# A change to a kernel

A Trainium2 kernel in Tile for eight cores. Each change is traced through the code before it is run; then its result is given, and at the end why.

## The reference

~~~python
import numpy as np
import jax
import jax.numpy as jnp
def _softmax(x, axis=-1):
    return jax.nn.softmax(x, axis=axis)
def _gelu(x):
    return jax.nn.gelu(x, approximate=True)
def _silu(x):
    return jax.nn.silu(x)
def _sigmoid(x):
    return jax.nn.sigmoid(x)
def _layernorm(x, axis=-1, eps=1e-05):
    m = jnp.mean(x, axis=axis, keepdims=True)
    v = jnp.var(x, axis=axis, keepdims=True)
    return (x - m) / jnp.sqrt(v + eps)
def _scatter_add(tgt, idx, src, axis=0):
    return tgt.at[idx].add(src)
def _segment_sum(src, seg, n):
    return jax.ops.segment_sum(src, seg, n)
kernel_name = 'mk_rec_standalone_d1_rec_r8_61f274'
def setup_float32(seed: int=0):
    np.random.seed(seed)
    _w = jnp.asarray
    def _rec_inputs():
        import jax
        import jax.numpy as jnp
        _rk = jax.random.key(0)
        r_x_emb = -0.000849101 + 1.0004 * jax.random.normal(jax.random.fold_in(_rk, 1), (512, 39, 16), jnp.float32)
        return r_x_emb
    r_x_emb = _rec_inputs()
    def _L0_rec_setup():
        import jax, jax.numpy as jnp
        import numpy as np
        NUM_FIELD = 39
        CIN_SIZE = [128, 128]
        EMBED_DIM = 16
        BATCH = 256
        key = jax.random.key(0)
        k1, k2, k3 = jax.random.split(key, 3)
        x_emb = jax.random.normal(k1, (BATCH, NUM_FIELD, EMBED_DIM), dtype=jnp.float32)
        W0 = jax.random.normal(k2, (CIN_SIZE[0], NUM_FIELD * NUM_FIELD), dtype=jnp.float32) * 0.02
        W1 = jax.random.normal(k3, (CIN_SIZE[1], CIN_SIZE[0] * NUM_FIELD), dtype=jnp.float32) * 0.02
        return {'x_emb': x_emb, 'W0': W0, 'W1': W1}
    _L0_rec_all = _L0_rec_setup()
    _L0_rec_in = {k: v for k, v in _L0_rec_all.items() if k in ('W0', 'W1')}
    del _L0_rec_all
    return {'r_x_emb': r_x_emb, 'L0_rec_W0': _L0_rec_in['W0'], 'L0_rec_W1': _L0_rec_in['W1']}
def reference_float32(r_x_emb, L0_rec_W0, L0_rec_W1):
    import jax
    import jax.numpy as jnp
    def _L0_rec_ref(x_emb, W0, W1):
        import jax, jax.numpy as jnp
        import numpy as np
        NUM_FIELD = 39
        CIN_SIZE = [128, 128]
        EMBED_DIM = 16
        BATCH = 256
        B, F, D = x_emb.shape
        x = x_emb
        outs = []
        for W in (W0, W1):
            last = x.shape[1]
            inter = (x[:, :, None, :] * x_emb[:, None, :, :]).reshape(B, last * F, D)
            x = jnp.einsum('bid,hi->bhd', inter, W)
            outs.append(x.sum(axis=-1))
        return jnp.concatenate(outs, axis=-1)
    y = _L0_rec_ref(r_x_emb, L0_rec_W0, L0_rec_W1)
    return y
_drawn_inputs = setup_float32
def setup_float32(seed=0):
    import zlib
    import numpy as np
    out = dict(_drawn_inputs(seed))
    spreads = {}
    factors = {}
    for name, (base, spread) in spreads.items():
        noise = np.random.default_rng([zlib.crc32(name.encode()), seed]).standard_normal(out[name].shape)
        drawn = base * np.exp(spread * noise) if base else spread * noise
        out[name] = jnp.asarray(drawn.astype(out[name].dtype))
    for name, factor in factors.items():
        out[name] = (out[name] * factor).astype(out[name].dtype)
    return out
def setup_inputs():
    return {k: jnp.asarray(v).astype(jnp.bfloat16) for k, v in setup_float32(0).items()}
def reference(**inputs):
    out = reference_float32(**{k: v.astype(jnp.float32) for k, v in inputs.items()})
    return jax.tree.map(lambda v: v.astype(jnp.bfloat16), out)
~~~

## The kernel

This version passes the check below.

~~~python
import ml_dtypes
import numpy as np
import concourse.bass as bass
from concourse import mybir
M8 = ("core_a", "core_b", "hbm")
F, D, H, BL = 39, 16, 128, 64
NT = 7
def input_shard_spec():
    return {"r_x_emb": (M8, None, None), "L0_rec_W1": (M8, None)}
T_SQ = (1, 2, 3, 4)
CC, CW = 10, 65
def _const_table():
    p = np.arange(128)
    mask = [
        ((p[:, None] // D) % n == np.arange(n)[None, :]).astype(np.float32) for n in (8, 2)
    ]
    corr = np.zeros((128, len(T_SQ), CW), np.float32)
    for k, t in enumerate(T_SQ):
        for r in range(117):
            i, sh = r % F, 3 * t + r // F
            corr[r, k, i] -= 0.5
            corr[r, k, (i + sh) % F] -= 0.5
    return np.concatenate(mask + [corr.reshape(128, -1)], axis=1).astype(ml_dtypes.bfloat16)
def kernel(tc, ins, outs):
    nc = tc.nc
    bf, f32 = mybir.dt.bfloat16, mybir.dt.float32
    mult, add = mybir.AluOpType.mult, mybir.AluOpType.add
    ACTF = mybir.ActivationFunctionType
    ET = mybir.EngineType
    x, w0, w1 = ins["r_x_emb"], ins["L0_rec_W0"], ins["L0_rec_W1"]
    out = outs[0]
    tab_np = _const_table()
    NCT = tab_np.shape[1]
    table = nc.inline_tensor(tab_np, name="ctable")
    with (
        tc.sbuf_pool(name="sb", bufs=1) as sb,
        tc.psum_pool(name="pacc", bufs=2) as pacc,
        tc.psum_pool(name="pb", bufs=5) as pb,
        tc.psum_pool(name="pm", bufs=1) as pm,
    ):
        xT = sb.tile([117, 512], bf, name="xT")
        A = [sb.tile([128, 512], bf, name=f"A{h}") for h in range(2)]
        Bd = {t: sb.tile([117, 512], bf, name=f"Bd{t}") for t in (5, 6)}
        ct = sb.tile([128, NCT], bf, name="ct")
        w0f = sb.tile([128, 58 * F], bf, name="w0f")
        w0T = sb.tile([117, NT, H], bf, name="w0T")
        w1s = sb.tile([128, 16 * F], bf, name="w1s")
        w1a = sb.tile([128, 8, 16 * F], bf, name="w1a")
        P = sb.tile([117, NT, BL * D], bf, name="P")
        xg = sb.tile([128, 8, 40], bf, name="xg")
        Xb2 = sb.tile([128, 5, 2, 40], bf, name="Xb2")
        Xb8 = sb.tile([128, 3, 8, 40], bf, name="Xb8")
        x1T = sb.tile([128, 8, H], bf, name="x1T")
        Gs = sb.tile([128, 40, BL], bf, name="Gs")
        opU = [sb.tile([64, H], f32, name=f"opU{k}") for k in range(3)]
        ob0 = [sb.tile([32, H], bf, name=f"ob0{h}") for h in range(2)]
        ob1 = [sb.tile([32, H], bf, name=f"ob1{h}") for h in range(2)]
        oall = sb.tile([64, 8, 2 * H], bf, name="oall")
        fence = sb.tile([1, 1], bf, name="fence")
        warm = sb.tile([128, 512], bf, name="warm")
        cyc = sb.tile([128, 58], bf, name="cyc")
        selB = sb.tile([128, 20, F], bf, name="selB")
        selS = sb.tile([128, 12, F], bf, name="selS")
        selA = sb.tile([117, 4, F], bf, name="selA")
        idt = sb.tile([128, 128], bf, name="idt")
        we2 = sb.tile([128, 19, 37], bf, name="we2")
        Dw = sb.tile([128, 21, F], bf, name="Dw")
        ident = idt[:]
        def free_ap(base, dims):
            return bass.AP(base.tensor, base.offset, [list(base.ap[0])] + dims)
        def sel(lo, hi, t):
            if t in T_SQ:
                return selS[lo:hi, 3 * t - 3 : 3 * t, :].rearrange("p r i -> p (r i)")
            n = 2 if t == 6 else 3
            return selB[lo:hi, 3 * t : 3 * t + n, :].rearrange("p r i -> p (r i)")
        ROWS = {0: (0, 64), 1: (64, 117)}
        xv = x[:, :, :].rearrange("b i d -> i b d")
        nc.sync.dma_start(out=xT[78:117, :].rearrange("i (b d) -> i b d", d=D), in_=xv[:, 0:32, :])
        for lo, hi in ((20 * F, F * F), (0, 20 * F)):
            nc.sync.dma_start(out=w0f[:, lo:hi], in_=w0[:, lo:hi])
        for lo, hi in ((0, F), (F, 59), (59, 2 * F), (2 * F, 3 * F)):
            nc.sync.dma_start(
                out=A[1][lo:hi, :].rearrange("i (b d) -> i b d", d=D),
                in_=xv[lo % F : lo % F + hi - lo, 32:64, :],
            )
        nc.sync.dma_start(
            out=w1s[:].rearrange("i (h j) -> i h j", j=F),
            in_=w1[:, :].rearrange("h (i j) -> i h j", j=F),
        )
        for lo, hi in ((0, 48), (48, 128)):
            nc.sync.dma_start(out=ct[lo:hi, :], in_=table[lo:hi, :])
        for lo, hi, f in ((0, F - 18, 18), (F - 18, F, 0)):
            nc.sync.dma_start(
                out=Bd[6][lo:hi, :].rearrange("i (b d) -> i b d", d=D), in_=xv[f : f + hi - lo, 32:64, :]
            )
        nc.sync.dma_start(out=Bd[6][F : 2 * F, :], in_=A[1][19 : 19 + F, :])
        nc.sync.dma_start(out=Bd[5][2 * F : 3 * F, :], in_=A[1][F + 17 : 2 * F + 17, :])
        with tc.manual_schedule(engines={ET.PE, ET.Activation, ET.DVE, ET.Pool}):
            nc.gpsimd.memset(cyc[:], 0.0)
            for lo, hi, k in ((0, F, 0), (0, F, -39), (64, 117, 14), (64, 117, -25)):
                nc.gpsimd.affine_select(
                    out=cyc[lo:hi, :], in_=cyc[lo:hi, :], compare_op=mybir.AluOpType.not_equal, fill=1.0,
                    base=k, pattern=[[1, 58]], channel_multiplier=-1,
                )
            nc.gpsimd.memset(cyc[64:78, :], 0.0)
            nc.gpsimd.memset(idt[:], 0.0)
            nc.gpsimd.affine_select(
                out=idt[:], in_=idt[:], compare_op=mybir.AluOpType.not_equal, fill=1.0,
                base=0, pattern=[[1, 128]], channel_multiplier=-1,
            )
            nc.vector.memset(warm[:], 0.0)
            nc.vector.memset(xT[0:78, :], 0.0)
            nc.vector.memset(Dw[:, 20, :], 0.0)
            nc.vector.memset(xg[:, :, F : F + 1], 1.0)
            nc.vector.tensor_copy(selA[:], free_ap(cyc[0:117, :], [[0, 4], [1, F]]))
            nc.vector.tensor_tensor(
                selS[:], free_ap(cyc[:, 3:], [[1, 12], [1, F]]), free_ap(cyc[:, :], [[0, 12], [1, F]]), op=add
            )
            nc.vector.tensor_copy(selB[:], free_ap(cyc[:, :], [[1, 20], [1, F]]))
            with tc.collective(
                replica_groups=[list(range(8))], shared_outs=[w1a[:], oall[:]], sems=3
            ) as cc:
                s_w1, s_a, s_b = cc.sems
                pw = pm.tile([128, 512], f32, name="pw", tag="m")
                pw1 = pacc.tile([128, 512], f32, name="pw1", tag="acc")
                def dummy(n, cols, dst=pw, lo=0, hi=128):
                    for _ in range(n):
                        nc.tensor.matmul(
                            dst[:, 0:cols], warm[lo:hi, 0:128], warm[lo:hi, 0:cols], start=True, stop=True
                        )
                def mk_B(t, h, rt, pool=pb, tag="b"):
                    m = 78 if t == 6 else 117
                    ps = pool.tile([128, 512], f32, name="psB", tag=tag)
                    lo, hi = ROWS[rt]
                    nc.tensor.matmul(ps[0:m, :], sel(lo, hi, t), A[h][lo:hi, :], start=True, stop=True)
                    return ps
                def prod(ps, t, h):
                    m = 78 if t == 6 else 117
                    dst = P[0:m, t, h * 512 : h * 512 + 512]
                    if t in T_SQ:
                        nc.scalar.activation(dst, ps[0:m, :], ACTF.Square, scale=0.5**0.5)
                    else:
                        nc.vector.tensor_tensor(dst, ps[0:m, :], A[h][0:m, :], op=mult)
                def mk_x1(t, h, acc, first=False, last=False, gs=range(4)):
                    m = 78 if t == 6 else 117
                    n = 4 // len(acc)
                    for g in gs:
                        nc.tensor.matmul(
                            acc[g // n][:, (g % n) * H : (g % n) * H + H],
                            P[0:m, t, h * 512 + g * 128 : h * 512 + g * 128 + 128],
                            w0T[0:m, t, :],
                            start=(first and g % n == 0),
                            stop=last,
                            skip_group_check=True,
                        )
                def mk_xg():
                    for g in range(8):
                        nc.tensor.matmul(
                            px[:, g * F : g * F + F], A[g // 4][64:117, (g % 4) * 128 : (g % 4) * 128 + 128],
                            idt[64:117, 78:117], start=(g == 0), stop=True, skip_group_check=True,
                        )
                def mk_Xbd(dst, g0, ng, c0, n):
                    nc.gpsimd.tensor_tensor(
                        dst[:],
                        free_ap(xg[:, g0 : g0 + ng, :], [[40, ng], [0, n], [1, 40]]),
                        free_ap(ct[:, c0:], [[0, ng], [1, n], [0, 40]]),
                        op=mult,
                    )
                def mk_G(gs, Xb, n, pools=(pb,) * 4, banks=None):
                    nr, w = 8 // n, 16 * n
                    pss = banks or [
                        pl.tile([128, 512], f32, name="psG", tag="b" if pl is pb else "m") for pl in pools[:nr]
                    ]
                    for k, g in enumerate(gs):
                        for rt in range(nr):
                            rows = slice(w * rt, w * rt + w)
                            nc.tensor.matmul(
                                pss[rt][:, k * 40 * n : (k + 1) * 40 * n],
                                x1T[rows, g, :],
                                Xb[rows, g if g < 5 else g - 5, :, :].rearrange("p b j -> p (b j)"),
                                start=True,
                                stop=True,
                            )
                    return pss
                def mk_Gc(g, pss, nb, c):
                    for ps, b0, b1 in ((pss[0], 0, nb), (pss[1], nb, 8)):
                        nc.tensor.matmul(
                            ps[32 * c : 32 * c + 32, 0 : 40 * (b1 - b0)], x1T[:, g, 32 * c : 32 * c + 32],
                            Xb8[:, g - 5, b0:b1, :].rearrange("p b j -> p (b j)"),
                            start=True, stop=True, tile_position=(0, 32 * c),
                        )
                def ev_Gc(g, pss, nb):
                    for eng, ps, b0, b1 in ((nc.scalar.copy, pss[0], 0, nb), (nc.vector.tensor_copy, pss[1], nb, 8)):
                        eng(
                            Gs[:, :, 8 * g + b0 : 8 * g + b1].rearrange("p j b -> p b j"),
                            ps[:, 0 : 40 * (b1 - b0)].rearrange("p (b j) -> p b j", j=40),
                        )
                def ev_G(pss, gs, n, rts=None):
                    nr, ng = len(pss), len(gs)
                    for rt in rts or range(nr):
                        src = pss[rt][:, 0 : ng * n * 40].rearrange("p (g b j) -> p g b j", g=ng, j=40)
                        dst = (
                            Gs[:, :, 8 * gs[0] : 8 * gs[0] + 8 * ng]
                            .rearrange("p j (g r b) -> p g r b j", g=ng, r=nr)[:, :, rt, :, :]
                        )
                        if rt % 2 == 0:
                            nc.scalar.copy(dst, src)
                        else:
                            nc.vector.tensor_copy(dst, src)
                dummy(28, 20)
                for _ in range(2):
                    dummy(1, 512, pw, 0, 64)
                    dummy(1, 512, pw1, 64, 128)
                psA = [pacc.tile([128, 512], f32, name="psA", tag="acc") for _ in range(2)]
                selA128 = selA[:].rearrange("p r i -> p (r i)")[64:117, 0:128]
                for q in range(2):
                    nc.tensor.matmul(
                        psA[q][:, 0:256], selA128, xT[64:117, q * 256 : q * 256 + 256], start=True, stop=True
                    )
                nc.scalar.copy(A[0][:, 0:256], psA[0][:, 0:256])
                nc.vector.tensor_copy(A[0][:, 256:512], psA[1][:, 0:256])
                b12 = []
                for t in (1, 2):
                    dummy(1, 512, pw, 0, 64)
                    for q in range(2):
                        ps = pb.tile([128, 512], f32, name="psB", tag="b")
                        nc.tensor.matmul(
                            ps[0:117, 0:256], sel(64, 117, t), xT[64:117, q * 256 : q * 256 + 256],
                            start=True, stop=True,
                        )
                        b12.append((t, q, ps))
                w0v = w0f[:, 0 : F * F].rearrange("p (a b) -> p a b", a=F)
                nc.gpsimd.tensor_copy(we2[:, :, 0:18], w0v[:, 20:39, 21:39])
                SR = 9
                def rect(eng, lo, hi):
                    eng.tensor_tensor(
                        Dw[:, lo:hi, 0:20],
                        free_ap(w0f[:, lo:], [[1, hi - lo], [40, 20]]),
                        free_ap(w0f[:, F * lo :], [[F, hi - lo], [40, 20]]),
                        op=add,
                    )
                rect(nc.gpsimd, SR, 20)
                nc.gpsimd.tensor_copy(Dw[:, 0, :], w0f[:, 0 : F * F : F + 1])
                for t, q, ps in b12:
                    nc.scalar.activation(
                        P[0:117, t, 256 * q : 256 * q + 256], ps[0:117, 0:256], ACTF.Square, scale=0.5**0.5
                    )
                nc.vector.tensor_copy(we2[:, :, 18:37], w0v[:, 20:39, 0:19])
                nc.vector.tensor_copy(
                    w0f[:, F * F :].rearrange("p (a b) -> p a b", a=19)[:, :, 20:39], w0v[:, 0:19, 20:39]
                )
                rect(nc.vector, 1, SR)
                b3 = mk_B(3, 0, 1)
                b0 = mk_B(0, 0, 0)
                prod(b3, 3, 0)
                b4 = mk_B(4, 0, 1)
                b5 = mk_B(5, 0, 0)
                prod(b4, 4, 0)
                nc.vector.tensor_tensor(
                    Dw[:, 1:20, 20:39],
                    free_ap(we2[:, :, :].rearrange("p a b -> p (a b)"), [[1, 19], [38, 19]]),
                    free_ap(w0f[:, 800 + F :], [[F, 19], [40, 19]]),
                    op=add,
                )
                prod(b0, 0, 0)
                prod(b5, 5, 0)
                pw0 = pacc.tile([117, 6, 64], bf, name="pw0", tag="acc")
                px = pm.tile([128, 512], f32, name="px", tag="m")
                pwx = px[0:117, 320:512].bitcast(bf).rearrange("p (t h) -> p t h", t=6)
                Dwf = Dw[:].rearrange("p s i -> p (s i)")
                for t in range(1, NT):
                    for q, dst in enumerate((pw0[:], pwx)):
                        rows = slice(64 * q, 64 * q + 64)
                        nc.tensor.transpose(
                            dst[:, t - 1, :], Dwf[rows, 117 * t : 117 * t + 117], idt[rows, rows]
                        )
                b6 = mk_B(6, 0, 1)
                b1 = mk_B(1, 1, 0)
                nc.scalar.copy(w0T[:, 1:NT, 0:64], pw0[:])
                for r in range(2):
                    nc.gpsimd.dma_start(out=Bd[5][r * F : r * F + F, :], in_=A[1][15 + r : 15 + r + F, :])
                prod(b6, 6, 0)
                mk_xg()
                for lo in (1, 4):
                    nc.scalar.copy(w0T[:, lo : lo + 3, 64:128], pwx[:, lo - 1 : lo + 2, :])
                b0 = mk_B(0, 1, 0)
                b2 = mk_B(2, 1, 1)
                nc.vector.tensor_copy(xg[:, :, 0:F], px[:, 0 : 8 * F].rearrange("p (g j) -> p g j", j=F))
                prod(b0, 0, 1)
                b4 = mk_B(4, 1, 1, pacc, "acc")
                b3 = mk_B(3, 1, 0)
                prod(b4, 4, 1)
                prod(b1, 1, 1)
                nc.gpsimd.tensor_copy(fence[:], w0T[0:1, 1, 64:65])
                cc.remote_dma_broadcast_einops(w1a[:], w1s[:], remote_sem=s_w1, repeat="R p f -> S p R f")
                cc.wait_inc(s_w1, 16, acquire=[w1a[:]])
                acc0 = [pacc.tile([128, 512], f32, name="acc0", tag="acc")]
                mk_x1(1, 0, acc0, first=True)
                for t in (2, 3):
                    mk_x1(t, 0, acc0)
                mk_x1(4, 0, acc0, gs=range(2))
                nc.tensor.matmul(px[:, 384:512], Dwf[:, 0:128], ident, start=True, stop=False, skip_group_check=True)
                for k, t in enumerate(T_SQ):
                    nc.tensor.matmul(
                        px[0:CW, 384:512], ct[0:117, CC + CW * k : CC + CW * k + CW], w0T[:, t, :],
                        start=False, stop=(t == T_SQ[-1]), skip_group_check=True,
                    )
                prod(b2, 2, 1)
                prod(b3, 3, 1)
                mk_Xbd(Xb2, 0, 5, 8, 2)
                mk_Xbd(Xb8, 5, 3, 0, 8)
                nc.vector.tensor_copy(w0T[:, 0, :], px[0:117, 384:512])
                prod(Bd[6], 6, 1)
                for lo in (512, 768):
                    nc.vector.tensor_tensor(
                        P[:, 5, lo : lo + 256], Bd[5][:, lo - 512 : lo - 256], A[1][0:117, lo - 512 : lo - 256], op=mult
                    )
                mk_x1(4, 0, acc0, gs=range(2, 4))
                for t in (5, 6):
                    mk_x1(t, 0, acc0)
                mk_x1(0, 0, acc0, last=True)
                nc.scalar.copy(x1T[:, 0:4, :], acc0[0][:].rearrange("p (g h) -> p g h", g=4))
                acc1 = [
                    pacc.tile([128, 512], f32, name="acc1", tag="acc"),
                    pm.tile([128, 512], f32, name="acc2", tag="m"),
                    pacc.tile([128, 512], f32, name="acc3", tag="acc"),
                ]
                ORDER = (1, 0, 2, 4, 6, 3, 5)
                def x1_group(g, ks=range(NT)):
                    for k in ks:
                        mk_x1(ORDER[k], 1, acc1, first=(k == 0), last=(k == 6), gs=(g,))
                x1_group(0, range(5))
                x1_group(1, range(2))
                x1_group(0, range(5, NT))
                x1_group(1, range(2, NT))
                nc.vector.tensor_copy(x1T[:, 4, :], acc1[0][:, 0:H])
                nc.scalar.copy(x1T[:, 5, :], acc1[1][:, 0:H])
                acc1.append(pacc.tile([128, 512], f32, name="acc4", tag="acc"))
                gh0 = mk_G(range(5), Xb2, 2)
                ev_G(gh0, range(5), 2)
                x1_group(2)
                nc.scalar.copy(x1T[:, 6, :], acc1[2][:, 0:H])
                ps7 = [acc1[3], pb.tile([128, 512], f32, name="acc5", tag="b")]
                for q in range(2):
                    for k in range(NT):
                        m = 78 if ORDER[k] == 6 else 117
                        nc.tensor.matmul(
                            ps7[q][:, 0:64], P[0:m, ORDER[k], 896:1024], w0T[0:m, ORDER[k], 64 * q : 64 * q + 64],
                            start=(k == 0), stop=(k == NT - 1),
                        )
                    nc.scalar.copy(x1T[:, 7, 64 * q : 64 * q + 64], ps7[q][:, 0:64])
                g5 = [pm.tile([128, 512], f32, name="psG", tag="m"), pb.tile([128, 512], f32, name="psG", tag="b")]
                g6, g7 = [[pb.tile([128, 512], f32, name="psG", tag="b") for _ in range(2)] for _ in range(2)]
                for g, pss in ((5, g5), (6, g6)):
                    for c in range(4):
                        mk_Gc(g, pss, 5, c)
                    ev_Gc(g, pss, 5)
                wv = w1a[:].rearrange("i r (h j) -> i (r h) j", j=F)
                QS = (64, 60)
                NU = ((18, 20), (17, 16))
                lowA = pacc.tile([64, 512], f32, name="po0", tag="acc")
                upA = pacc.tile([128, 512], f32, name="po1", tag="acc")
                pf = [pb.tile([128, 512], f32, name="pf0", tag="b")]
                lowB = [
                    pm.tile([64, 512], f32, name="po2", tag="m"),
                    pb.tile([64, 512], f32, name="po4", tag="b"),
                ]
                upB = [
                    pb.tile([128, 512], f32, name="po3", tag="b"),
                    pb.tile([128, 512], f32, name="po5", tag="b"),
                ]
                pf.append(pb.tile([128, 512], f32, name="pf1", tag="b"))
                def po(h, upper, q):
                    return (upB[q] if upper else lowB[q]) if h else (upA if upper else lowA)
                def mk_out0(h):
                    nc.tensor.matmul(pf[h][64 + 32 * h : 96 + 32 * h, 0:H], Gs[:, F, 32 * h : 32 * h + 32], ident,
                                     start=True, stop=True, tile_position=(0, 64 + 32 * h))
                def cols(h, q):
                    return (QS[h], H) if q else (0, QS[h])
                def mk_out(h, q, j):
                    nu = NU[h][q]
                    upper = int(j < nu)
                    c, (lo, hi) = 2 * upper + q, cols(h, q)
                    nc.tensor.matmul(
                        po(h, upper, q)[32 * c : 32 * c + 32, 0 : hi - lo],
                        Gs[:, j, 32 * h : 32 * h + 32], wv[:, lo:hi, j],
                        start=j in (0, nu), stop=j in (nu - 1, F - 1), tile_position=(0, 32 * c),
                    )
                def up_half(h, q, k):
                    lo, hi = cols(h, q)
                    n = 64 if h == 0 else 32
                    nc.scalar.copy(
                        opU[k][32 * q : 32 * q + n, 0 : hi - lo], po(h, 1, q)[64 + 32 * q : 64 + 32 * q + n, 0 : hi - lo]
                    )
                def add_half(h, q, k):
                    lo, hi = cols(h, q)
                    rows = slice(32 * q, 32 * q + 32)
                    nc.vector.tensor_tensor(
                        ob1[h][:, lo:hi], po(h, 0, q)[rows, 0 : hi - lo], opU[k][rows, 0 : hi - lo], op=add
                    )
                def send(dst, src, sem):
                    cc.remote_dma_broadcast_einops(dst, src, remote_sem=sem, repeat="R p f -> S p R f")
                streams = []
                for upper in range(2):
                    for q in range(2):
                        items = []
                        for h in range(2):
                            n = cols(h, q)[1] - cols(h, q)[0]
                            js = range(NU[h][q]) if upper else range(NU[h][q], F)
                            items += [(h, n, (mk_out, h, q, j)) for j in js]
                            if upper and h == 0:
                                items.insert(len(items) - (0 if q else 8), (q, H, (mk_out0, q)))
                        items.insert(1, (0, 320, (mk_Gc, 7, g7, 4, 2 * upper + q)))
                        streams.append(items)
                GATE = 25.6 * 64
                order = []
                for c, items in enumerate(streams):
                    at = 0
                    for h, n, op in items:
                        at = max(at, GATE * h)
                        order.append((at, len(order), op))
                        at += n
                left = 4
                for _, _, (f, *a) in sorted(order, key=lambda o: o[:2]):
                    f(*a)
                    if f is mk_Gc:
                        left -= 1
                        if left == 0:
                            ev_Gc(7, g7, 4)
                for h in range(2):
                    nc.scalar.copy(ob0[h][:], pf[h][64 + 32 * h : 96 + 32 * h, 0:H])
                    if h == 0:
                        up_half(0, 0, 0)
                        send(oall[0:32, :, 0:H], ob0[0][:], s_a)
                        for q in range(2):
                            add_half(0, q, 0)
                        send(oall[0:32, :, H:], ob1[0][:], s_a)
                    else:
                        send(oall[32:64, :, 0:H], ob0[1][:], s_b)
                for q in range(2):
                    up_half(1, q, 1 + q)
                for q in range(2):
                    lo, hi = cols(1, q)
                    add_half(1, q, 1 + q)
                    send(oall[32:64, :, H + lo : H + hi], ob1[1][:, lo:hi], s_b)
                cc.wait_inc(s_a, 32, acquire=[oall[0:32]])
                cc.wait_inc(s_b, 48, acquire=[oall[32:64]])
        ov = out[:, :].rearrange("(r k b) f -> k b r f", r=8, k=2)
        for h in range(2):
            nc.sync.dma_start(out=ov[h], in_=oall[32 * h : 32 * h + 32])
~~~

## The check

Each version is built for the chip and then run in the instruction-level simulator with its race detector on. The run must end, and the outputs must be finite and agree with the reference within bounds. A version can fail by a data race, a semaphore race, a deadlock, NaN or inf, wrong values, a read of memory that it has not written, or a refusal by the build. The simulator fills memory that was never written with NaN and refuses most reads of bytes that still belong to an earlier tile. Tile gives a tile its slot at its first write; tiles of one tag take their slots in the order in which the code first writes them, while other ready work may be reordered; a deadlock over slots is found when the kernel is built. The race detector takes semaphore waits and drains, with what follows from them, as order. Queue order serves between TensorE's matmuls and transposes, except in the row-tile case below; on another engine it does not order a compute instruction's write after an earlier compute instruction's read, whatever the distance. It also counts as data races, when nothing orders them, two engines on one PSUM bank and 32-partition quadrant, reads included; two matmuls from different row tiles of one tiling mode into one bank and quadrant; and two Pool instructions in which different Q7 cores both read or both write the same 16 partitions, the cores being counted from each operand's start partition. A wait on an engine's compute instruction covers its earlier compute instructions. Most reads of SBUF or PSUM bytes last written under another tensor's name are refused, padding included.

## Change 1, to the kernel above

~~~diff
--- before.py
+++ after.py
@@ -156,8 +156,8 @@
                 def mk_xg():
                     for g in range(8):
                         nc.tensor.matmul(
-                            px[:, g * F : g * F + F], A[g // 4][64:117, (g % 4) * 128 : (g % 4) * 128 + 128],
-                            idt[64:117, 78:117], start=(g == 0), stop=True, skip_group_check=True,
+                            px[:, g * F : g * F + F], A[g // 4][0:F, (g % 4) * 128 : (g % 4) * 128 + 128],
+                            idt[0:F, 0:F], start=(g == 0), stop=True, skip_group_check=True,
                         )
                 def mk_Xbd(dst, g0, ng, c0, n):
                     nc.gpsimd.tensor_tensor(
@@ -254,6 +254,8 @@
                 b0 = mk_B(0, 0, 0)
                 prod(b3, 3, 0)
                 b4 = mk_B(4, 0, 1)
+                px = pm.tile([128, 512], f32, name="px", tag="m")
+                mk_xg()
                 b5 = mk_B(5, 0, 0)
                 prod(b4, 4, 0)
                 nc.vector.tensor_tensor(
@@ -265,24 +267,22 @@
                 prod(b0, 0, 0)
                 prod(b5, 5, 0)
                 pw0 = pacc.tile([117, 6, 64], bf, name="pw0", tag="acc")
-                px = pm.tile([128, 512], f32, name="px", tag="m")
                 pwx = px[0:117, 320:512].bitcast(bf).rearrange("p (t h) -> p t h", t=6)
                 Dwf = Dw[:].rearrange("p s i -> p (s i)")
-                for t in range(1, NT):
-                    for q, dst in enumerate((pw0[:], pwx)):
+                for q, dst in ((1, pwx), (0, pw0[:])):
+                    for t in range(1, NT):
                         rows = slice(64 * q, 64 * q + 64)
                         nc.tensor.transpose(
                             dst[:, t - 1, :], Dwf[rows, 117 * t : 117 * t + 117], idt[rows, rows]
                         )
                 b6 = mk_B(6, 0, 1)
                 b1 = mk_B(1, 1, 0)
+                nc.scalar.copy(w0T[:, 1:3, 64:128], pwx[:, 0:2, :])
                 nc.scalar.copy(w0T[:, 1:NT, 0:64], pw0[:])
                 for r in range(2):
                     nc.gpsimd.dma_start(out=Bd[5][r * F : r * F + F, :], in_=A[1][15 + r : 15 + r + F, :])
                 prod(b6, 6, 0)
-                mk_xg()
-                for lo in (1, 4):
-                    nc.scalar.copy(w0T[:, lo : lo + 3, 64:128], pwx[:, lo - 1 : lo + 2, :])
+                nc.scalar.copy(w0T[:, 3:NT, 64:128], pwx[:, 2:, :])
                 b0 = mk_B(0, 1, 0)
                 b2 = mk_B(2, 1, 1)
                 nc.vector.tensor_copy(xg[:, :, 0:F], px[:, 0 : 8 * F].rearrange("p (g j) -> p g j", j=F))
@@ -291,7 +291,7 @@
                 b3 = mk_B(3, 1, 0)
                 prod(b4, 4, 1)
                 prod(b1, 1, 1)
-                nc.gpsimd.tensor_copy(fence[:], w0T[0:1, 1, 64:65])
+                nc.gpsimd.tensor_copy(fence[:], w0T[0:1, 3, 64:65])
                 cc.remote_dma_broadcast_einops(w1a[:], w1s[:], remote_sem=s_w1, repeat="R p f -> S p R f")
                 cc.wait_inc(s_w1, 16, acquire=[w1a[:]])
                 acc0 = [pacc.tile([128, 512], f32, name="acc0", tag="acc")]
@@ -310,8 +310,11 @@
                 mk_Xbd(Xb2, 0, 5, 8, 2)
                 mk_Xbd(Xb8, 5, 3, 0, 8)
                 nc.vector.tensor_copy(w0T[:, 0, :], px[0:117, 384:512])
-                prod(Bd[6], 6, 1)
                 for lo in (512, 768):
+                    nc.vector.tensor_tensor(
+                        P[0:78, 6, lo : lo + 256], Bd[6][0:78, lo - 512 : lo - 256], A[1][0:78, lo - 512 : lo - 256],
+                        op=mult,
+                    )
                     nc.vector.tensor_tensor(
                         P[:, 5, lo : lo + 256], Bd[5][:, lo - 512 : lo - 256], A[1][0:117, lo - 512 : lo - 256], op=mult
                     )
~~~

### Trace

1. The hunks, in order.
 - `mk_xg`: the stationary operand moves from `A[..][64:117, ..]` to `A[..][0:F, ..]`, and the moving operand from `idt[64:117, 78:117]` to `idt[0:F, 0:F]`. The output stays `px[:, g*39 : g*39+39]`.
 - `px` (tag "m", one slot) and `mk_xg()` move up, between `mk_B(4, 0, 1)` and `mk_B(5, 0, 0)`.
 - The transposes run all of q=1 into `pwx` (in `px`) first, then all of q=0 into `pw0`.
 - The evacuation of `pwx` is split 1:3 and 3:7, with the first part ahead of the `pw0` copy. The later `mk_xg()` goes.
 - `fence` reads `w0T[0:1, 3, 64:65]`.
 - `prod(Bd[6], 6, 1)` becomes two halves, interleaved with the halves of t=5.

2. Values of the new `mk_xg`. Row i of `A[0]` comes from `selA128`: column i for i<39 selects field i, so rows 0..38 hold fields 0..38. `A[1][0:39]` is loaded by the DMA with (lo, hi) = (0, F). The old slice took rows 78..116, the third copy of the same 39 fields. `idt[0:39, 0:39]` is an identity, so the product is the same 128 x 39 block. K is 39 on both operands and both start at partition 0, so the operands are legal.

3. Does anything read those operands unwritten? `A[0]` is written by `nc.scalar.copy(A[0][:, 0:256], ...)` and the DVE copy, `A[1]` by the DMAs, and `idt` by Pool, all earlier in the code under the same names. Tile draws the waits. Closed.

4. Bank contents. `px` is one 2 KiB bank. `mk_xg` fills fp32 columns 0..311: g=0 is 0..38, g=3 is 117..155, g=7 is 273..311. Only g=0 carries `start`; the rest find clear bits and overwrite. `pwx` is columns 320..511 viewed as bf16: 192 x 2 = 384 = 6 x 64. The transposes now come after `mk_xg`. By the Trainium skill's PSUM page a 2-byte transpose clears the bank's bits but not its data, and columns 0..311 are not written again before the DVE copy into `xg`. The values hold, if the writes are ordered.

5. Are those two sets of TensorE writes ordered? `mk_xg` now contracts partitions 0..38. K=39 exceeds 32 and fits 64, so it occupies the 64-row tile at row 0. The q=1 transposes read `Dwf[rows, ...]` and `idt[rows, rows]` with rows = 64..127, the 64-row tile at row 64. Both write the bank of `px`: `mk_xg` with M=128 writes partitions 0..127, and each transpose writes 0..116, so all four quadrants are shared. Before the change `mk_xg` read 64:117, the same row tile as the q=1 transposes, and queue order covered that pair. Now the row tiles differ within one tiling mode, and within one mode, bank and quadrant the check takes queue order between TensorE writes only where row tiles agree. A semaphore path from the last `mk_xg` matmul to the first transpose is therefore needed.

6. Search for that path; PE's waits after `mk_xg` come first.
 - `mk_B(5, 0, 0)` takes a "b" slot. The five slots went to b12[0..3] and b3; b0 reused b12[0]'s, b4 b12[1]'s, and b5 reuses b12[2]'s. Its wait is on the ACT Square of b12[2], which itself waited on a PE matmul far ahead of `mk_xg`. No path.
 - Transpose t=1, q=1 reads `Dwf[64:128, 117:234]`, which is Dw rows 3..5. Their writers are `rect(nc.vector, 1, SR)` and the DVE `tensor_tensor` into `Dw[:, 1:20, 20:39]`. That `tensor_tensor` reads `we2` and `w0f` only.
 - Later transposes also need `rect(nc.gpsimd, SR, 20)`, whose input is `w0f`, and for t=6 `Dw[:, 20, :]`, a memset.

7. Could the DVE wait cover `mk_xg` indirectly? DVE's queue up to that `tensor_tensor` is: memsets, selection tables, the copy from `psA[1]`, the `we2` and `w0f` copies, `rect`. The last PE result it waited for is `psA[1]`. `prod(b3, 3, 0)` and `prod(b4, 4, 0)` are on ScalarE because 3 and 4 are in `T_SQ`. `prod(b0, 0, 0)` and `prod(b5, 5, 0)` are on DVE but come after the `tensor_tensor`. Pool's queue waits on no PE result either. No instruction on any engine reads `px` between `mk_xg` and the transposes; the first reader is `nc.scalar.copy(w0T[:, 1:3, 64:128], pwx[:, 0:2, :])`, afterwards. No path is found.

8. Might Tile add the wait itself, both being writes to one tile? The columns are disjoint, and for two TensorE instructions in one bank Tile gives queue order only, which is not enough across row tiles. The Trainium skill's PSUM page says that different row tiles must not access one bank at the same time, that software must synchronise them, and that the collision raises an error or silently wrong sums. The pair stays open: `mk_xg` g=7 against transpose t=1, q=1, with only b5's matmul, which writes another bank, between them.

9. Does the earlier occupant of the slot show a hidden order? `pw` took dummies from rows 0:64, and the old `px` began with transposes from rows 64:128. There b5's wait on the Square of b12[2] implies PE's b12[2] matmul, issued after the last such dummy, so that crossing was covered by a semaphore. It gives nothing for `mk_xg`, which is issued after b12. The new `px` start against those dummies is row tile 0 against row tile 0, which is fine.

10. The remaining places. `w0T[:, 1:3]` takes `pwx` entries 0..1 and `w0T[:, 3:7]` entries 2..5; 2 + 4 = 6 covers all. `fence` reads slot 3, column 64, written by the second copy. The Bd[6] halves use 78 partitions and columns 512..767 and 768..1023, as the whole did. `pw0` after `pwx` reuses the "acc" slot that ScalarE freed from `psA[0]`. The later `px[:, 384:512]` matmul contracts 128 rows, another tiling mode, and follows reads of `pwx`. Nothing fails here.

11. Weighing: values, shapes and slots hold. The one fault is the pair in one PSUM bank from row tiles 0 and 64, without a semaphore between, and it exists on every schedule because PE's order is fixed by the code. It also comes before any output could go wrong. The remaining doubt is whether K=39 is placed in a 64-row tile; 39 above 32 points to it. The forecast is a data race on the bank of `px`.

Verdict before the run: it fails with a data race (chance of passing: 6 in 100).

### Result

The version failed with a data race.

~~~text
concourse.bass_interp.WorkerRaceCondition: Worker process crashed during simulation: 1 (exit code 1), 2 (exit code 1), 3 (exit code 1), 4 (exit code 1), 5 (exit code 1), 6 (exit code 1), 7 (exit code 1), 8 (exit code 1)
Worker 1 raised bass_rust.PsumBankConflict: PSUM bank conflict (core 0): PE WRITE(px_250) and the earlier PE WRITE(px_250) both use PSUM bank 7, partitions 0-31, and nothing orders them: the earlier instruction is PE instruction #102 and engine PE is only synchronized with PE instructions through #78. PSUM collision: two Tensor Engine matmuls from different row tiles (stationary operands at SBUF partitions 0 and 64, tiling mode 64x128) write the same PSUM bank quadrant (partitions 0-127 and 0-116) without ordering. The PE array runs different row tiles of one tiling mode concurrently; on trn2  [cut]
Prior Instruction I-258 :  PE Matmult out=[dt.float32@px_250_set+273:[[512, 128], [1, 39]]] in=[dt.bfloat16@idt_136_set:[[128, 39], [1, 39]], dt.bfloat16@A1_108_set+384:[[512, 39], [1, 128]]] start_tensor_calc=False stop_tensor_calc=True tile_size=(64, 128) tile_position=(0, 0) ldweights=False  update:S[PE_88]+=8 layer=timed_kernel
Current Instruction I-266 :  PE Matmult out=[dt.bfloat16@px_250_set+640:[[1024, 117], [1, 64]]] in=[dt.bfloat16@idt_136_set+8256:[[128, 64], [1, 64]], dt.bfloat16@Dw_138_set+52533:[[819, 64], [1, 117]]] start_tensor_calc=True stop_tensor_calc=True is_transpose=True tile_size=(64, 128) tile_position=(64, 0) ldweights=False  layer=timed_kernel
Prior Instruction Traceback:
File "kernel.py", line 258, in kernel
mk_xg()
File "kernel.py", line 158, in mk_xg
nc.tensor.matmul(
~~~

## Trying a fix

Steps 5 to 8 found this fault. `mk_xg` g=7 is PE #102, row tile 0 (`tile_position=(0, 0)`); the current write is the first q=1 transpose at (64, 0). Both write bank 7, `px_250`, synchronized only through #78. A repair must restore row tile 64.

~~~diff
--- before.py
+++ after.py
@@ -157,6 +157,6 @@
                     for g in range(8):
                         nc.tensor.matmul(
-                            px[:, g * F : g * F + F], A[g // 4][0:F, (g % 4) * 128 : (g % 4) * 128 + 128],
-                            idt[0:F, 0:F], start=(g == 0), stop=True, skip_group_check=True,
+                            px[:, g * F : g * F + F], A[g // 4][64:117, (g % 4) * 128 : (g % 4) * 128 + 128],
+                            idt[64:117, 78:117], start=(g == 0), stop=True, skip_group_check=True,
                         )
                 def mk_Xbd(dst, g0, ng, c0, n):
@@ -256,6 +256,6 @@
                 b4 = mk_B(4, 0, 1)
                 px = pm.tile([128, 512], f32, name="px", tag="m")
+                b5 = mk_B(5, 0, 0)
                 mk_xg()
-                b5 = mk_B(5, 0, 0)
                 prod(b4, 4, 0)
                 nc.vector.tensor_tensor(
~~~

All `px` writes before its first read now come from row tile 64, where queue order serves. The last `pw` dummy is row tile 0 in the same bank; b4's wait reaches only b12[1], ahead of that dummy, but b5's wait reaches b12[2], behind it. Values stay the kernel's own, and the transposes leave columns 0..311 intact. The passing kernel already read `pwx` after bits were cleared, so a hidden second fault is unlikely. Chance of passing: 91 in 100.

The patched version passed the check.

The pass confirms that no unordered pair is left in `px`'s bank; the patched version was not run on a chip. It cures the fault and gives up `mk_xg` at row tile 0 and its place ahead of b5's matmul. No run tested either hunk alone. "A repair must restore row tile 64" is false: a semaphore wait between `mk_xg` g=7 and the first q=1 transpose would also serve.

## Why change 1 failed

By the Trainium skill's PSUM page, different row tiles of one tiling mode may not write one bank and quadrant at once, and software must order them. Before the change `mk_xg` and the q=1 transposes shared a row tile, so queue order protected them.

A chip may be exposed too: the page reports error 1004 at four or more fp32 columns. Whether this pair overlaps, with b5's matmul between, was not run.

The trace in hindsight. Step 5 decided it, and steps 6 and 7 recount correctly: b5 is the eighth "b" tile and takes b12[2]'s slot, and DVE's last PE input before the `Dw[:, 1:20, 20:39]` add is `psA[1]`. Step 9's account of b5's wait also holds, and the patched version relies on it.

Step 2 is false in "The old slice took rows 78..116": the slice was 64:117, 53 rows, of which `idt[64:117, 78:117]` kept 78..116.

Step 11's open doubt, whether K=39 sits in a 64-row tile, is settled by the printed `tile_size`. No second fault showed.

To carry over. When a small-K matmul's operands move to other start partitions, recheck every TensorE write into the same PSUM bank and 32-partition quadrant for its row tile. Where two differ in one tiling mode, look for a semaphore path between them, since disjoint columns and queue order do not suffice.
